# A change to a kernel

A Trainium2 kernel in raw Bass. Each change is traced through the code before it is run; then its result is given, and at the end why.

## The inputs

From the reference program:

~~~python
kernel_name = 'mk_seq_preln_d1_jaxref_r4_61c83c'
_drawn_inputs = setup_inputs
def setup_inputs(seed: int=0):
    np.random.seed(seed)
    _w = jnp.asarray
    def _L0_attn_setup():
        import jax, jax.numpy as jnp
        import numpy as np
        D_MODEL = 256
        N_HEADS = 16
        D_HEAD = D_MODEL // N_HEADS
        B, T = (2, 512)
        EPS = 1e-05
        key = jax.random.key(seed)
        ks = jax.random.split(key, 5)
        s = 1.0 / np.sqrt(D_MODEL)
        return {'x': jax.random.normal(ks[0], (B, T, D_MODEL), dtype=jnp.float32), 'W_q': jax.random.normal(ks[1], (D_MODEL, D_MODEL), dtype=jnp.float32) * s, 'W_k': jax.random.normal(ks[2], (D_MODEL, D_MODEL), dtype=jnp.float32) * s, 'W_v': jax.random.normal(ks[3], (D_MODEL, D_MODEL), dtype=jnp.float32) * s, 'W_o': jax.random.normal(ks[4], (D_MODEL, D_MODEL), dtype=jnp.float32) * s, 'gn_weight': jnp.ones((D_MODEL,), dtype=jnp.float32), 'gn_bias': jnp.zeros((D_MODEL,), dtype=jnp.float32)}
    _L0_attn_in = _L0_attn_setup()
    def _L0_ffn_setup():
        import jax, jax.numpy as jnp
        import numpy as np
        E = 8
        TOPK = 2
        PRIME = 11
        HASH_OFF = 7919
        N_SHARED = 1
        key = jax.random.key(seed)
        ks = jax.random.split(key, 8)
        B, T, C, Hs, Hr = (4, 2048, 256, 512, 256)
        sc = lambda k, shape, fan: jax.random.normal(k, shape, jnp.float32) * fan ** (-0.5)
        return {'x': jax.random.normal(ks[0], (B, T, C), jnp.float32), 't_emb': jax.random.normal(ks[1], (B, C), jnp.float32), 'sw1': sc(ks[2], (C, Hs), C), 'sb1': jnp.zeros((Hs,), jnp.float32), 'sw3': sc(ks[3], (C, Hs), C), 'sb3': jnp.zeros((Hs,), jnp.float32), 'sw2': sc(ks[4], (Hs, C), Hs), 'sb2': jnp.zeros((C,), jnp.float32), 'w1': sc(ks[5], (E, C, Hr), C), 'b1': jnp.zeros((E, Hr), jnp.float32), 'w2': sc(ks[6], (E, Hr, C), Hr), 'b2': jnp.zeros((E, C), jnp.float32)}
    _L0_ffn_in = _L0_ffn_setup()
    _d = {'L0_attn_x': _L0_attn_in['x'], 'L0_attn_W_q': _L0_attn_in['W_q'], 'L0_attn_W_k': _L0_attn_in['W_k'], 'L0_attn_W_v': _L0_attn_in['W_v'], 'L0_attn_W_o': _L0_attn_in['W_o'], 'L0_attn_gn_weight': _L0_attn_in['gn_weight'], 'L0_attn_gn_bias': _L0_attn_in['gn_bias'], 'L0_ffn_t_emb': _L0_ffn_in['t_emb'], 'L0_ffn_sw1': _L0_ffn_in['sw1'], 'L0_ffn_sb1': _L0_ffn_in['sb1'], 'L0_ffn_sw3': _L0_ffn_in['sw3'], 'L0_ffn_sb3': _L0_ffn_in['sb3'], 'L0_ffn_sw2': _L0_ffn_in['sw2'], 'L0_ffn_sb2': _L0_ffn_in['sb2'], 'L0_ffn_w1': _L0_ffn_in['w1'], 'L0_ffn_b1': _L0_ffn_in['b1'], 'L0_ffn_w2': _L0_ffn_in['w2'], 'L0_ffn_b2': _L0_ffn_in['b2']}
    _x0 = _d['L0_attn_x']
    _d['L0_attn_x'] = jax.random.normal(jax.random.fold_in(jax.random.key(seed), 1), (4, 1024, 256), dtype=_x0.dtype)
    del _x0
    return _d
def setup_inputs(seed=0):
    import zlib
    import numpy as np
    out = dict(_drawn_inputs(seed))
    spreads = {'L0_attn_gn_weight': (1.0, 0.2),
     'L0_attn_gn_bias': (0.0, 0.1),
     'L0_ffn_sb1': (0.0, 0.375),
     'L0_ffn_sb3': (0.0, 0.393),
     'L0_ffn_sb2': (0.0, 0.1),
     'L0_ffn_b1': (0.0, 0.503),
     'L0_ffn_b2': (0.0, 0.341)}
    factors = {}
    for name, (base, spread) in spreads.items():
        noise = np.random.default_rng([zlib.crc32(name.encode()), seed]).standard_normal(out[name].shape)
        drawn = base * np.exp(spread * noise) if base else spread * noise
        out[name] = jnp.asarray(drawn.astype(out[name].dtype))
    for name, factor in factors.items():
        out[name] = (out[name] * factor).astype(out[name].dtype)
    return out
~~~

## The kernel

This version passes the check below. Parts that the changes do not touch are left out, as marked.

~~~python
from contextlib import ExitStack
import concourse.bass as bass
from concourse import mybir
F32 = mybir.dt.float32
F32R = mybir.dt.float32r
ALU = mybir.AluOpType
ACT = mybir.ActivationFunctionType
P = 128
NBATCH, T, D = 4, 1024, 256
CB = D // P
NH, DH = 16, 16
EPS = 1e-5
SUPER = 256
NSUP = T // SUPER
TILES = SUPER // P
CH = 64
CPS = SUPER // CH
CPB = T // CH
GROUPS = NH * DH // P
PAIRS = 4
NE = 8
HS, HR = 512, 256
MS, MR = HS // P, HR // P
HALF = T // 2
ORDER = [NE - 1] + list(range(NE - 1))
MASK_COLS = dict(ident=(0, P), blockmask=(P, 2 * P), headmean=(2 * P, 3 * P), causal=(3 * P, 3 * P + CH),
                  parity=(3 * P + CH, 3 * P + CH + 2))
MASK_W = 3 * P + CH + 2
class SplitWeight:
    def __init__(self, nc, ctx, name, shape, lo_first=False):
        if not lo_first:
            self.hi = ctx.enter_context(nc.sbuf_tensor(name + "_hi", shape, F32R))
        with nc.sbuf_tensor(name + "_raw", shape, F32) as self.raw:
            pass
        self.lo = ctx.enter_context(nc.sbuf_tensor(name + "_lo", shape, F32R))
        if lo_first:
            self.hi = ctx.enter_context(nc.sbuf_tensor(name + "_hi", shape, F32R))
# ... lines 38 to 40 left out
def ahead(b, s, k):
    return b + (s + k) // NSUP, (s + k) % NSUP
def moe_retention(nc, xa, xs, wattn, gnw, gnb, sw1, sw3, sw2, w1, w2, sb1, sb3, b1, sb2, b2, decay, masks, out):
    x1_dram = nc.dram_tensor("x1_scratch", [NBATCH, P, NE * D], F32).ap()
    last = NBATCH - 1
    with ExitStack() as ctx:
        def sem(name):
            return ctx.enter_context(nc.semaphore(name))
        banks = [ctx.enter_context(nc.psum_tensor(f"bank{i}", [P, 512], F32)) for i in range(8)]
        p_bank, s_bank, y_bank = banks[0:2], banks[2], banks[3:5]
# ... lines 51 to 57 stand in the diff
        sw1_split = SplitWeight(nc, ctx, "sw1", [P, CB, HS])
        sw3_split = SplitWeight(nc, ctx, "sw3", [P, CB, HS])
        wo_split = SplitWeight(nc, ctx, "wo", [P, 1, CB, D])
        msk = sb("msk", [P, MASK_W])
# ... lines 62 to 85 left out
        with ExitStack() as phase1:
            def sb1_(name, shape, dt=F32):
                return sb(name, shape, dt, phase1)
            y0 = sb1_("y0", [P, GROUPS, SUPER])
            yT = sb1_("yT", [P, GROUPS, T])
            yn = sb1_("yn", [P, GROUPS, T])
            yhi = sb1_("yhi", [P, GROUPS, T], F32R)
            ylo = sb1_("ylo", [P, GROUPS, T], F32R)
            xin = [sb1_(f"xin{i}", [P, TILES, D]) for i in range(NSUP)]
            dec = sb1_("dec", [P, 2, GROUPS, T])
# ... lines 96 to 105 stand in the diff
                vtok[i] = sb1_(f"vtok{i}", [P, TILES, GROUPS, P])
                vexp[i] = sb1_(f"vexp{i}", [P, CPS, GROUPS * PAIRS, 32])
            pm = [sb1_(f"pm{i}", [P, 2 * PAIRS, CH]) for i in range(2)]
            state = [sb1_(f"state{i}", [P, GROUPS, P]) for i in range(2)]
        gf2 = sb("gf2", [P, HALF])
        ehi = [sb(f"ehi{i}", [P, MR, 2 * P], F32R) for i in range(4)]
        elo = [sb(f"elo{i}", [P, MR, 2 * P], F32R) for i in range(4)]
        ghi1 = sb("ghi1", [P, MS, HALF], F32R)
        glo1 = sb("glo1", [P, MS, HALF], F32R)
        xl = sb("xl", [P, NE, D])
        w1_split = SplitWeight(nc, ctx, "w1", [P, NE, CB, HR], lo_first=True)
        x2hi = sb("x2hi", [P, CB, T + P], F32R)
        x2lo = sb("x2lo", [P, CB, T + P], F32R)
        sw2_split = SplitWeight(nc, ctx, "sw2", [P, MS, D])
        w2_split = SplitWeight(nc, ctx, "w2", [P, NE, MR, D])
        ghi = [sb("ghi0", [P, MS, HALF], F32R), ghi1]
        glo = [sb("glo0", [P, MS, HALF], F32R), glo1]
        sil = [sb(f"sil{i}", [P, HALF]) for i in range(2)]
# ... lines 124 to 131 stand in the diff
        wo_hi, wo_lo = wo_split.hi[:, 0], wo_split.lo[:, 0]
        x_landed = [sem(f"x_landed{i}") for i in range(NSUP)]
        w_landed = [sem(f"w{n}_landed") for n in "qkvo"]
        dec0_landed, dec_landed, msk_landed, gn_landed = (sem(n) for n in ("dec0_landed", "dec_landed", "msk_landed", "gn_landed"))
        xres_landed, x1_stored = sem("xres_landed"), sem("x1_stored")
        whi_ready, wlo_ready, cleared, half_set = (sem(n) for n in ("whi_ready", "wlo_ready", "cleared", "half_set"))
        dve_passed, pool_passed = sem("dve_passed"), sem("pool_passed")
# ... lines 139 to 148 stand in the diff
            sem(n) for n in ("y_stats", "gn_aggr", "gn_mean", "gn_dev", "gn_sq", "gn_e", "gn_var"))
        gn_ve, gn_rstd, gn_a, gn_ma, gn_ready = (sem(n) for n in ("gn_ve", "gn_rstd", "gn_a", "gn_ma", "gn_ready"))
        yn_ready, yhi_ready, ylo_ready, o_done, x1_ready = (
            sem(n) for n in ("yn_ready", "yhi_ready", "ylo_ready", "o_done", "x1_ready"))
        w2_landed = sem("w2_landed")
        c2_landed, bias_landed, xl_landed, xr_landed, stored = (
            sem(n) for n in ("c2_landed", "bias_landed", "xl_landed", "xr_landed", "stored"))
        w1_landed, w1_hi, w1_lo = sem("w1_landed"), sem("w1_hi"), sem("w1_lo")
        sw2_landed, sw2_hi, w2_hi, w2_lo = sem("sw2_landed"), sem("sw2_hi"), sem("w2_hi"), sem("w2_lo")
        bias_ready, bias_part = sem("bias_ready"), sem("bias_part")
        ln2_stats, ln2_aggr, ln2_var, ln2_rstd, xn2_ready = (
            sem(n) for n in ("ln2_stats", "ln2_aggr", "ln2_var", "ln2_rstd", "xn2_ready"))
        t2_done, x2hi_ready, x2lo_ready = sem("t2_done"), sem("x2hi_ready"), sem("x2lo_ready")
# ... lines 162 to 167 left out
        def _(sp):
# ... lines 169 to 228 left out
        def _(pe):
            def split_product(o, w, x, first=True, last=True):
                n = len(w)
                for c in range(n):
                    for j, (l, r) in enumerate(((0, 0), (1, 0), (0, 1))):
                        mm = nc.tensor.matmul(o, w[c][l], x[c][r], start=first and c == 0 and j == 0,
                                              stop=last and c == n - 1 and j == 2)
                return mm
            def transpose_x(b, s):
# ... lines 238 to 242 left out
                for c in range(CB):
                    for t in range(TILES):
                        mm = nc.tensor.transpose(bank[:, c * SUPER + t * P:c * SUPER + (t + 1) * P],
                                                 xin[s][:, t, c * P:(c + 1) * P], ident)
                mm.then_inc(t_done, 1)
            def project(b, s):
# ... lines 249 to 252 left out
                for i, (bank, done) in enumerate(((b_bank, q_done), (c_bank, k_done))):
# ... lines 254 to 261 left out
                    for g in range(GROUPS):
                        w = [(wqkv_split.hi[:, i, c, g * P:(g + 1) * P], wqkv_split.lo[:, i, c, g * P:(g + 1) * P]) for c in range(CB)]
                        mm = split_product(bank[:, g * SUPER:(g + 1) * SUPER], w, x)
# ... lines 265 to 269 left out
                for t in range(TILES):
                    w = [(xhi[:, c, t * P:(t + 1) * P], xlo[:, c, t * P:(t + 1) * P]) for c in range(CB)]
                    mm = split_product(a_bank[:, t * D:(t + 1) * D], w, [(wqkv_split.hi[:, 2, c, :], wqkv_split.lo[:, 2, c, :]) for c in range(CB)])
                mm.then_inc(v_done, 1)
            def k_by_tokens(b, s):
                h = b * NSUP + s
                pe.wait_ge(kT_ready, h + 1)
                pe.wait_ge(qT_ready, h + 1)
                for t in range(TILES):
                    for g in range(GROUPS):
                        o = (t * GROUPS + g) * P
                        mm = nc.tensor.transpose(b_bank[:, o:o + P], kT[s % 2][:, g, t * P:(t + 1) * P], ident)
                mm.then_inc(kt_done, 1)
            def scores(b, s, c):
# ... lines 284 to 295 stand in the diff
                m = s * CPS + c
                if not (isinstance(n, int) and n < 2):
                    pe.wait_ge(y_copied, n - 1)
# ... lines 299 to 307 left out
                for g in range(GROUPS):
                    for p in range(PAIRS):
                        mm = nc.tensor.matmul(y_bank[c % 2][32 * p:32 * p + 32, g * CH:(g + 1) * CH],
# ... lines 311 to 318 left out
                for g in range(GROUPS):
                    mm = nc.tensor.matmul(s_bank[:, g * P:(g + 1) * P], ktok[s % 2][lo:lo + CH, t, g, :],
# ... lines 321 to 323 left out
            def head_means(b):
                pe.wait_ge(kT_ready, (b + 1) * NSUP if isinstance(b, int) and b == last else b * NSUP + (NSUP + 2))
                pe.wait_ge(gn_aggr, b + 1)
                nc.tensor.matmul(c_bank[:, 0:GROUPS], headmean, y_mv[:, :, 0], start=True, stop=True).then_inc(gn_mean, 1)
# ... lines 328 to 330 left out
            def output(b, j, bank):
# ... lines 332 to 335 left out
                for i in range(2):
                    at = (2 * j + i) * P
                    w = [(yhi[:, c, at:at + P], ylo[:, c, at:at + P]) for c in range(CB)]
                    mm = split_product(bank[:, i * D:(i + 1) * D], w, [(wo_hi[:, c, :], wo_lo[:, c, :]) for c in range(CB)])
                mm.then_inc(o_done, 1)
            def step(b, s, norm=False, out=False):
                static = isinstance(b, int)
                g = b * NSUP + s
                more = [not (static and g + k >= NBATCH * NSUP) for k in range(3)]
                if more[1]:
                    project(*ahead(b, s, 1))
                for c in range(CPS):
                    if c == 0:
                        scores(b, s, 0)
                    if c + 1 < CPS:
# ... lines 351 to 380 stand in the diff
                    pe.wait_ge(x2lo_ready, b * 4 + 2)
                elif i == 1:
                    pe.wait_ge(x2lo_ready, b * 4 + 4)
                x = [(x2hi[:, c, half * HALF:(half + 1) * HALF], x2lo[:, c, half * HALF:(half + 1) * HALF]) for c in range(CB)]
                for w13, bank, done, read in ((sw1_split, h1_bank, h1_done, sil_ready), (sw3_split, h3_bank, h3_done, gf_ready)):
                    if i >= 2:
                        pe.wait_ge(read, b * 8 + (i - 1))
                    w = [(w13.hi[:, c, m * P:(m + 1) * P], w13.lo[:, c, m * P:(m + 1) * P]) for c in range(CB)]
                    split_product(bank[m % 2][:], w, x).then_inc(done, 1)
            def expert(b, q):
# ... lines 391 to 397 left out
                for m in range(MR):
                    w = [(w1_split.hi[:, e, c, m * P:(m + 1) * P], w1_split.lo[:, e, c, m * P:(m + 1) * P]) for c in range(CB)]
                    mm = split_product(e_bank[q % 4][:, m * 2 * P:(m + 1) * 2 * P], w, x)
                mm.then_inc(e_done, 1)
            def slot(b, s):
# ... lines 403 to 406 left out
                half, at = s // 4, slice(s % 4 * P, (s % 4 + 1) * P)
# ... lines 408 to 417 left out
                split_product(o_bank[s % 2][:, 0:D], g, w).then_inc(slot_done, 1)
            def experts(b, more):
                for q in range(3):
                    expert(b, q)
                for q in range(3, NE):
                    expert(b, q)
# ... lines 424 to 431 stand in the diff
            transpose_x(0, 0)
            transpose_x(0, 1)
            project(0, 0)
# ... lines 435 to 437 left out
            with pe.Fori(0, NBATCH - 1) as b:
                step(b, 2)
                step(b, 3)
                step(b + 1, 0, norm=True)
# ... lines 442 to 458 stand in the diff
            pe.wait_ge(w2_lo, 3)
            with pe.Fori(0, last) as b:
                experts(b, True)
                for i in range(2 * MS):
# ... lines 463 to 465 left out
        def _(act):
# ... lines 467 to 470 left out
            def copy_v(b, s):
# ... lines 472 to 476 left out
                for f in range(2):
                    for h2 in range(2):
                        last = nc.scalar.activation(dst[64 * h2:64 * h2 + 64, :, f, :, h2, :],
                                                    src[64 * f:64 * f + 64, :, :, h2, :], ACT.Copy)
                last.then_inc(v_copied, 1)
            def copy_k(b, s):
# ... lines 483 to 497 stand in the diff
                if s == 0 and c == 0 and not (isinstance(b, int) and b == 0):
                    act.wait_ge(y0_moved, b)
                dst = y0[:, :, c * CH:(c + 1) * CH] if s == 0 else yT[:, :, (s * CPS + c) * CH:(s * CPS + c + 1) * CH]
                nc.scalar.activation(dst,
                                     y_bank[c % 2][:, 0:GROUPS * CH].rearrange("p (g i) -> p g i", g=GROUPS),
                                     ACT.Copy).then_inc(y_copied, 1)
            def normalise_y(b):
                act.wait_ge(gn_ready, b + 1)
                act.wait_ge(y0_moved, b + 1)
                for g in range(GROUPS):
                    nc.scalar.activation(yn[:, g, :].rearrange("p (s k u) -> p s k u", s=NE, k=CPB),
                                         yT[:, g, :].rearrange("p (k s u) -> p s k u", s=NE, k=CPB),
                                         ACT.Identity, bias=y_b[:, g:g + 1], scale=y_a[:, g:g + 1]).then_inc(yn_ready, 1)
            def high_y(b, g):
                act.wait_ge(yn_ready, b * GROUPS + (g + 1))
                nc.scalar.activation(yhi[:, g, :], yn[:, g, :], ACT.Copy).then_inc(yhi_ready, 1)
            def step(b, s, norm=False, out=False):
                static = isinstance(b, int)
# ... lines 516 to 543 stand in the diff
                es = slice(part * NE // 2, (part + 1) * NE // 2)
                nc.scalar.activation(w1_split.hi[:, es], w1_split.raw[:, es], ACT.Copy).then_inc(w1_hi, 1)
            def high_w2(part):
                if part == 0:
# ... lines 548 to 561 stand in the diff
                if i >= 2:
                    act.wait_ge(gf_ready, b * 8 + (i - 1))
                nc.scalar.activation(sil[i % 2][:], h1_bank[i % 2][:], ACT.Silu, bias=s1b[:, m:m + 1]).then_inc(sil_ready, 1)
            def high_gate(b, i):
                act.wait_ge(gf_ready, b * 8 + (i + 1))
                nc.scalar.activation(ghi[i // MS][:, i % MS, :], gf[i % 3][:], ACT.Copy).then_inc(ghi_ready, 1)
            def experts(b, more):
                for q in range(NE):
# ... lines 570 to 578 left out
                    ge.then_inc(gelu_ready, 1)
                    act.wait_ge(gelu_ready, b * NE + (q + 1))
                    nc.scalar.activation(ehi[expert_buffer(e)][:], hf[q % 2][:], ACT.Copy).then_inc(ehi_ready, 1)
# ... lines 582 to 589 stand in the diff
                act.wait_ge(w_landed[i], 16)
                nc.scalar.activation(wqkv_split.hi[:, i], wqkv_split.raw[:, i], ACT.Copy).then_inc(whi_ready, 1)
                if i == 1:
                    high_x(0, 0)
# ... lines 594 to 602 stand in the diff
            act.wait_ge(sw13_landed, 32)
            for w in (sw1_split, sw3_split):
                nc.scalar.activation(w.hi[:], w.raw[:], ACT.Copy).then_inc(sw13_hi, 1)
            step(0, 1)
            with act.Fori(0, NBATCH - 1) as b:
                step(b, 2)
                step(b, 3)
                step(b + 1, 0, norm=True)
# ... lines 611 to 633 stand in the diff
            act.wait_ge(x1_stored, NBATCH * 16)
            with act.Fori(0, last) as b:
                experts(b, True)
                for i in range(2 * MS):
# ... lines 638 to 642 left out
        def _(dve):
            def passed(s, value):
                dve.wait_ge(s, value)
                dve.sem_inc(dve_passed, 1)
# ... lines 647 to 658 left out
            def ln_apply(b, s):
                h = b * NSUP + s
                dve.wait_ge(ln_rstd, h + 1)
                for t in range(TILES):
# ... lines 663 to 676 stand in the diff
                nc.vector.tensor_tensor(xlo[:].rearrange("p c t -> p (c t)"), t_bank(h)[:],
                                        xhi[:].rearrange("p c t -> p (c t)").bitcast(F32), ALU.subtract).then_inc(xlo_ready, 1)
            def decay_qk(b, s, i):
# ... lines 680 to 682 left out
                nc.vector.tensor_tensor(dst[s % 2][:], bank[:].rearrange("p (g t) -> p g t", g=GROUPS),
                                        dec[:, i, :, s * SUPER:(s + 1) * SUPER], ALU.mult).then_inc(ready, 1)
# ... lines 685 to 706 left out
            def gn_spread(b):
                dve.wait_ge(gn_mean, b + 1)
                nc.vector.tensor_copy(y_mh[:], c_bank[:, 0:GROUPS])
                nc.vector.tensor_tensor(y_d[:], c_bank[:, 0:GROUPS], y_mv[:, :, 0], ALU.subtract).then_inc(gn_dev, 1)
                dve.wait_ge(gn_dev, b + 1)
                nc.vector.tensor_tensor(y_dd[:], y_d[:], y_d[:], ALU.mult).then_inc(gn_sq, 1)
                dve.wait_ge(gn_sq, b + 1)
                nc.vector.tensor_tensor(y_e[:], y_dd[:], y_mv[:, :, 1], ALU.add).then_inc(gn_e, 1)
            def gn_eps(b):
                dve.wait_ge(gn_var, b + 1)
                nc.vector.tensor_scalar(y_ve[:], c_bank[:, 8:8 + GROUPS], EPS, None, ALU.add).then_inc(gn_ve, 1)
            def gn_affine(b):
                dve.wait_ge(gn_rstd, b + 1)
                nc.vector.tensor_tensor(y_a[:], y_r[:], gn_w[:], ALU.mult).then_inc(gn_a, 1)
                dve.wait_ge(gn_a, b + 1)
                nc.vector.tensor_tensor(y_ma[:], y_mh[:], y_a[:], ALU.mult).then_inc(gn_ma, 1)
                dve.wait_ge(gn_ma, b + 1)
                nc.vector.tensor_tensor(y_b[:], gn_b[:], y_ma[:], ALU.subtract).then_inc(gn_ready, 1)
            def low_y(b, g):
                dve.wait_ge(yhi_ready, b * GROUPS + (g + 1))
                nc.vector.tensor_tensor(ylo[:, g, :], yn[:, g, :], yhi[:, g, :].bitcast(F32), ALU.subtract).then_inc(ylo_ready, 1)
            def residual(b, j, bank):
                if j == 0:
                    dve.wait_ge(xres_landed, (b + 1) * 16)
                dve.wait_ge(o_done, b * 4 + (j + 1))
                part = xres[:, 2 * j:2 * j + 2, :].rearrange("p s d -> p (s d)")
                nc.vector.tensor_tensor(part, bank[:], part, ALU.add).then_inc(x1_ready, 1)
            def step(b, s, norm=False, out=False):
                static = isinstance(b, int)
                g = b * NSUP + s
                more = [not (static and g + k >= NBATCH * NSUP) for k in range(3)]
# ... lines 738 to 741 left out
                if more[2]:
                    ln_sums(*ahead(b, s, 2))
                if more[1]:
                    decay_qk(*ahead(b, s, 1), 0)
# ... lines 746 to 793 stand in the diff
                for t in range(4):
                    bs = nc.vector.bn_stats(ln2_st[:, t, :], xl[:, 4 * half + t, :])
                bs.then_inc(ln2_stats, 1)
                passed(ln2_stats, b * 2 + (half + 1))
# ... lines 798 to 800 left out
                dve.wait_ge(ln2_aggr, b * 2 + (half + 1))
                nc.vector.tensor_scalar(ln2_ve[:], ln2_mv[:, :, 1], EPS, None, ALU.add).then_inc(ln2_var, 1)
            def ln2_apply(b, half):
                dve.wait_ge(ln2_rstd, b * 2 + (half + 1))
                for t in range(4):
# ... lines 806 to 821 stand in the diff
                    dve.wait_ge(glo_ready, b * 8 + (i - 2))
                dve.wait_ge(h3_done, b * 8 + (i + 1))
                dve.wait_ge(sil_ready, b * 8 + (i + 1))
                nc.vector.scalar_tensor_tensor(gf[i % 3][:], h3_bank[i % 2][:], s3b[:, m:m + 1], sil[i % 2][:],
                                               ALU.add, ALU.mult).then_inc(gf_ready, 1)
            def low_gate(b, i):
                half, m = i // MS, i % MS
# ... lines 829 to 840 left out
            def experts(b, more):
# ... lines 842 to 844 left out
                for q in range(2, NE):
                    if more and q in (2, 4):
                        ln2_sums(b + 1, q // 2 - 1)
                    low_expert(b, q)
                    if more and q in (2, 4):
# ... lines 850 to 857 stand in the diff
                dve.wait_ge(*hi_done)
                nc.vector.scalar_tensor_tensor(w.flat(w.lo, first, end), w.flat(w.raw, first, end), scale,
                                               w.flat(w.hi, first, end).bitcast(F32), ALU.mult, ALU.subtract).then_inc(w2_lo, 1)
            for i in range(2):
                nc.vector.memset(vexp[i][:], 0.0).then_inc(cleared, 1)
# ... lines 863 to 865 left out
            def low_w(i):
# ... lines 867 to 869 left out
                nc.vector.tensor_tensor(lo, raw, hi.bitcast(F32), ALU.subtract).then_inc(wlo_ready, 1)
# ... lines 871 to 874 left out
            low_w(2)
            dve.wait_ge(msk_landed, 16)
            dve.wait_ge(dec0_landed, 16)
# ... lines 878 to 885 stand in the diff
            step(0, 0)
            step(0, 1)
            with dve.Fori(0, NBATCH - 1) as b:
                step(b, 2)
                step(b, 3)
                step(b + 1, 0, norm=True)
                step(b + 1, 1, out=True)
            step(NBATCH - 1, 2)
            step(NBATCH - 1, 3)
# ... lines 895 to 905 stand in the diff
            low_y(last, 1)
            low_gate(0, 1)
# ... lines 908 to 920 stand in the diff
                low_gate(0, i - 1)
            with dve.Fori(0, last) as b:
                experts(b, True)
                for i in range(2 * MS):
# ... lines 925 to 929 left out
        def _(pool):
            def passed(s, value):
                pool.wait_ge(s, value)
                pool.sem_inc(pool_passed, 1)
# ... lines 934 to 939 left out
            def move_y0(b):
                if not (isinstance(b, int) and b == 0):
# ... lines 942 to 952 stand in the diff
                    move_y0(b)
            def ln2_power(b, half):
                pool.wait_ge(ln2_var, b * 2 + (half + 1))
# ... lines 956 to 974 left out
            def slot_bias_means():
                passed(bias_part, NE + 1)
                nc.gpsimd.tensor_scalar(slot_bias[:], slot_bias[:], 0.25, None, ALU.mult).then_inc(bias_part, 1)
                pool.wait_ge(bias_part, NE + 2)
                nc.gpsimd.tensor_tensor(slot_bias[:], slot_bias[:], sbias[:].unsqueeze(1).broadcast_to([P, NE, D]),
# ... lines 980 to 989 stand in the diff
                low_w(w, sw13_hi, i + 1, 0, CB, sw13_lo)
            with pool.Fori(0, NBATCH - 1) as b:
# ... lines 992 to 1009 left out
def constants():
# ... lines 1011 to 1022 left out
    masks[:, slice(*MASK_COLS["causal"])] = np.tile(time[None, :] >= time[:, None], (2, 1))
# ... lines 1024 to 1063 left out
~~~

## The check

Each version is built for the chip and then run in the instruction-level simulator with its race detector on. The run must end, and the outputs must be finite and agree with the reference within bounds. A version can fail by a data race, a semaphore race, a deadlock, NaN or inf, wrong values, a read of memory that it has not written, or a refusal by the build. The simulator fills memory that was never written with NaN and refuses most reads of bytes that still belong to an earlier tile.

## Change 1, to the kernel above

~~~diff
--- before.py
+++ after.py
@@ -51,7 +51,6 @@
         a_bank, b_bank, c_bank = banks[5:8]
         last_out_bank = (c_bank, y_bank[0], y_bank[1], s_bank)
         h1_bank, h3_bank = (a_bank, p_bank[0]), (b_bank, p_bank[1])
-        t2_bank = (a_bank, b_bank, p_bank[0], p_bank[1])
         e_bank, o_bank = (*y_bank, a_bank, b_bank), (s_bank, c_bank)
         def sb(name, shape, dt=F32, stack=ctx):
             return stack.enter_context(nc.sbuf_tensor(name, shape, dt))
@@ -96,10 +95,12 @@
             wqkv_split = SplitWeight(nc, phase1, "wqkv", [P, 3, CB, D])
             xhi = sb1_("xhi", [P, CB, SUPER], F32R)
             xlo = sb1_("xlo", [P, CB, SUPER], F32R)
-            qexp, keo, qT, kT, ktok, vtok, vexp = ([None, None] for _ in range(7))
+            qexp_hi, qexp_lo, keo_hi, keo_lo, qT, kT, ktok, vtok, vexp = ([None, None] for _ in range(9))
             for i in range(2):
-                qexp[i] = sb1_(f"qexp{i}", [P, CPS, GROUPS, PAIRS, CH])
-                keo[i] = sb1_(f"keo{i}", [P, CPS, GROUPS, 2, CH])
+                qexp_hi[i] = sb1_(f"qexp_hi{i}", [P, CPS, GROUPS, PAIRS, CH], F32R)
+                qexp_lo[i] = sb1_(f"qexp_lo{i}", [P, CPS, GROUPS, PAIRS, CH], F32R)
+                keo_hi[i] = sb1_(f"keo_hi{i}", [P, CPS, GROUPS, 2, CH], F32R)
+                keo_lo[i] = sb1_(f"keo_lo{i}", [P, CPS, GROUPS, 2, CH], F32R)
                 qT[i] = sb1_(f"qT{i}", [P, GROUPS, SUPER])
                 kT[i] = sb1_(f"kT{i}", [P, GROUPS, SUPER])
                 ktok[i] = sb1_(f"ktok{i}", [P, TILES, GROUPS, P])
@@ -124,8 +125,14 @@
         gf = [sb("gf0", [P, HALF]), sb("gf1", [P, HALF]), gf2]
         def const(name):
             return msk[:, slice(*MASK_COLS[name])]
+        def by_chunks(a):
+            return a[:].rearrange("p g (c j) -> p c g j", c=CPS)
         def t_bank(h):
             return p_bank[0] if isinstance(h, int) and h == 1 else a_bank
+        def t2_bank(b, j):
+            if isinstance(b, int) and b == 0:
+                return (a_bank, b_bank, c_bank, c_bank)[j]
+            return (a_bank, b_bank, p_bank[0], p_bank[1])[j]
         def expert_buffer(e):
             return 3 if e == NE - 1 else e % 3
         ident, blockmask, headmean, causal, parity = (const(n) for n in ("ident", "blockmask", "headmean", "causal", "parity"))
@@ -139,10 +146,10 @@
         ln_stats, ln_aggr, ln_var, ln_rstd, xn_ready = (sem(n) for n in ("ln_stats", "ln_aggr", "ln_var", "ln_rstd", "xn_ready"))
         t_done, xhi_ready, xlo_ready = sem("t_done"), sem("xhi_ready"), sem("xlo_ready")
         q_done, k_done, v_done, kt_done = (sem(n) for n in ("q_done", "k_done", "v_done", "kt_done"))
-        keo_ready, y0_moved = sem("keo_ready"), sem("y0_moved")
+        keo_hi_ready, keo_ready, y0_moved = sem("keo_hi_ready"), sem("keo_ready"), sem("y0_moved")
         sw13_landed, sw13_hi, sw13_lo = sem("sw13_landed"), sem("sw13_hi"), sem("sw13_lo")
-        qT_ready, kT_ready, v_copied, ktok_copied, qexp_ready = (
-            sem(n) for n in ("qT_ready", "kT_ready", "v_copied", "ktok_copied", "qexp_ready"))
+        qT_ready, kT_ready, v_copied, ktok_copied, qexp_hi_ready, qexp_lo_ready = (
+            sem(n) for n in ("qT_ready", "kT_ready", "v_copied", "ktok_copied", "qexp_hi_ready", "qexp_lo_ready"))
         sc_done, pm_ready, y_done, y_copied, s_done, s_ready = (
             sem(n) for n in ("sc_done", "pm_ready", "y_done", "y_copied", "s_done", "s_ready"))
         y_stats, gn_aggr, gn_mean, gn_dev, gn_sq, gn_e, gn_var = (
@@ -284,12 +291,13 @@
                 n = (b * NSUP + s) * CPS + c
                 if c == 0:
                     pe.wait_ge(keo_ready, b * NSUP + (s + 1))
-                    pe.wait_ge(qexp_ready, b * NSUP + (s + 1))
+                    pe.wait_ge(qexp_lo_ready, (b * NSUP + (s + 1)) * PAIRS)
                 if not (isinstance(n, int) and n < 2):
                     pe.wait_ge(pm_ready, n - 1)
                 for g in range(GROUPS):
-                    mm = nc.tensor.matmul(p_bank[c % 2][:, g * PAIRS * CH:(g + 1) * PAIRS * CH],
-                                          keo[s % 2][:, c, g, :, :], qexp[s % 2][:, c, g, :, :], start=True, stop=True)
+                    mm = split_product(p_bank[c % 2][:, g * PAIRS * CH:(g + 1) * PAIRS * CH],
+                                       [(keo_hi[s % 2][:, c, g, :, :], keo_lo[s % 2][:, c, g, :, :])],
+                                       [(qexp_hi[s % 2][:, c, g, :, :], qexp_lo[s % 2][:, c, g, :, :])])
                 mm.then_inc(sc_done, 1)
             def retain(b, s, c):
                 n = (b * NSUP + s) * CPS + c
@@ -351,30 +359,41 @@
                         scores(b, s, c + 1)
                     elif more[1]:
                         k_by_tokens(*ahead(b, s, 1))
-                    if out and c == CPS - 1:
+                    if out and c >= 2:
                         output(b - 1, c, c_bank)
                     retain(b, s, c)
                     if c == 0 and more[2]:
                         transpose_x(*ahead(b, s, 2))
-                    if c == 0 and not more[1]:
-                        transpose_x2(0, 0)
+                    if norm and c == 0:
+                        head_means(b - 1)
                     if norm and c == 1:
-                        head_means(b - 1)
-                    if norm and c == 2:
                         head_vars(b - 1)
-                    if out and c < CPS - 1:
+                    if out and c < 2:
                         output(b - 1, c, c_bank)
+                    if not more[1]:
+                        if c == 0:
+                            for j in range(3):
+                                transpose_x2(0, j)
+                        if c == 2:
+                            transpose_x2(0, 3)
+                            pe.wait_ge(c2_landed, 48)
+                            pe.wait_ge(sw13_lo, 2)
+                            shared(0, 0)
                 if out:
                     pe.wait_ge(x1_ready, b * 4)
-            def transpose_x2(b, half):
-                if not (isinstance(b, int) and b == 0) and half == 0:
+            def transpose_x2(b, j):
+                half, c = j // CB, j % CB
+                if isinstance(b, int) and b == 0:
+                    if j == 3:
+                        pe.wait_ge(x2lo_ready, 3)
+                elif j == 0:
                     pe.wait_ge(gelu_ready, b * NE)
-                pe.wait_ge(xn2_ready, b * 2 + (half + 1))
-                for c in range(CB):
-                    for t in range(4):
-                        mm = nc.tensor.transpose(t2_bank[2 * half + c][:, t * P:(t + 1) * P],
-                                                 xl[:, 4 * half + t, c * P:(c + 1) * P], ident)
-                    mm.then_inc(t2_done, 1)
+                if c == 0:
+                    pe.wait_ge(xn2_ready, b * 2 + (half + 1))
+                for t in range(4):
+                    mm = nc.tensor.transpose(t2_bank(b, j)[:, t * P:(t + 1) * P],
+                                             xl[:, 4 * half + t, c * P:(c + 1) * P], ident)
+                mm.then_inc(t2_done, 1)
             def shared(b, i):
                 half, m = i // MS, i % MS
                 if i == 0:
@@ -424,8 +443,8 @@
                     slot(b, q - 3)
                 slot(b, NE - 3)
                 if more:
-                    transpose_x2(b + 1, 0)
-                    transpose_x2(b + 1, 1)
+                    for j in range(4):
+                        transpose_x2(b + 1, j)
                 slot(b, NE - 2)
                 slot(b, NE - 1)
             pe.wait_ge(msk_landed, 16)
@@ -442,17 +461,15 @@
                 step(b + 1, 1, out=True)
             step(NBATCH - 1, 2)
             step(NBATCH - 1, 3)
-            transpose_x2(0, 1)
+            pe.wait_ge(x2lo_ready, 4)
             head_means(last)
-            pe.wait_ge(c2_landed, 48)
-            pe.wait_ge(sw13_lo, 2)
-            shared(0, 0)
+            shared(0, 1)
             head_vars(last)
-            for i in range(1, MS):
+            for i in range(2, MS + 1):
                 shared(0, i)
             for j in range(4):
                 output(last, j, last_out_bank[j])
-            for i in range(MS, 2 * MS):
+            for i in range(MS + 1, 2 * MS):
                 shared(0, i)
             pe.wait_ge(x1_ready, NBATCH * 4)
             pe.wait_ge(w1_lo, 4)
@@ -483,15 +500,14 @@
                 h = b * NSUP + s
                 act.wait_ge(kt_done, h + 1)
                 nc.scalar.activation(ktok[s % 2][:].rearrange("p t g n -> p (t g n)"), b_bank[:], ACT.Copy).then_inc(ktok_copied, 1)
-            def spread_q(b, s, pairs):
-                h = b * NSUP + s
-                if 0 in pairs:
-                    act.wait_ge(qT_ready, h + 1)
-                for p in pairs:
+            def spread_q(b, s):
+                h = b * NSUP + s
+                act.wait_ge(qT_ready, h + 1)
+                for p in range(PAIRS):
                     at = slice(32 * p, 32 * p + 32)
-                    cp = nc.scalar.activation(qexp[s % 2][at, :, :, p, :], qT[s % 2][at].rearrange("p g (c i) -> p c g i", c=CPS), ACT.Copy)
-                if PAIRS - 1 in pairs:
-                    cp.then_inc(qexp_ready, 1)
+                    cp = nc.scalar.activation(qexp_hi[s % 2][at, :, :, p, :], qT[s % 2][at].rearrange("p g (c i) -> p c g i", c=CPS),
+                                              ACT.Copy)
+                cp.then_inc(qexp_hi_ready, 1)
             def copy_y(b, s, c):
                 n = (b * NSUP + s) * CPS + c
                 act.wait_ge(y_done, n + 1)
@@ -516,28 +532,32 @@
                 g = b * NSUP + s
                 more = [not (static and g + k >= NBATCH * NSUP) for k in range(3)]
                 if more[1]:
+                    spread_q(*ahead(b, s, 1))
                     copy_v(*ahead(b, s, 1))
                 copy_y(b, s, 0)
                 if more[2]:
                     high_x(*ahead(b, s, 2))
                 if not more[1]:
+                    high_x2(0, 0)
+                    high_x2(0, 1)
                     high_w1(0)
-                    high_x2(0, 0)
-                if more[1]:
-                    spread_q(*ahead(b, s, 1), (0, 1))
                 copy_y(b, s, 1)
-                if more[1]:
-                    spread_q(*ahead(b, s, 1), (2, 3))
+                if not more[1]:
+                    high_x2(0, 2)
                 copy_y(b, s, 2)
+                if norm:
+                    normalise_y(b - 1)
                 if more[1]:
                     copy_k(*ahead(b, s, 1))
                 else:
-                    high_w1(1)
+                    high_x2(0, 3)
+                    silu(0, 0)
                 copy_y(b, s, 3)
                 if norm:
-                    normalise_y(b - 1)
                     for g in range(GROUPS):
                         high_y(b - 1, g)
+                if not more[1]:
+                    high_w1(1)
             def high_w1(part):
                 if part == 0:
                     act.wait_ge(w1_landed, 16)
@@ -548,14 +568,13 @@
                     act.wait_ge(w2_landed, 16)
                 es = slice(part * NE // 2, (part + 1) * NE // 2)
                 nc.scalar.activation(w2_split.hi[:, es], w2_split.raw[:, es], ACT.Copy, scale=0.25).then_inc(w2_hi, 1)
-            def high_x2(b, half):
-                for c in range(CB):
-                    j = 2 * half + c
-                    act.wait_ge(t2_done, b * 4 + (j + 1))
-                    cp = nc.scalar.activation(x2hi[:, c, half * HALF:(half + 1) * HALF], t2_bank[j][:], ACT.Copy)
-                    if half == 0:
-                        cp = nc.scalar.activation(x2hi[:, c, T:T + P], t2_bank[j][:, 0:P], ACT.Copy)
-                    cp.then_inc(x2hi_ready, 1)
+            def high_x2(b, j):
+                half, c = j // CB, j % CB
+                act.wait_ge(t2_done, b * 4 + (j + 1))
+                cp = nc.scalar.activation(x2hi[:, c, half * HALF:(half + 1) * HALF], t2_bank(b, j)[:], ACT.Copy)
+                if half == 0:
+                    cp = nc.scalar.activation(x2hi[:, c, T:T + P], t2_bank(b, j)[:, 0:P], ACT.Copy)
+                cp.then_inc(x2hi_ready, 1)
             def silu(b, i):
                 m = i % MS
                 act.wait_ge(h1_done, b * 8 + (i + 1))
@@ -582,8 +601,8 @@
                     if q == 1:
                         high_gate(b, 2 * MS - 1)
                 if more:
-                    high_x2(b + 1, 0)
-                    high_x2(b + 1, 1)
+                    for j in range(4):
+                        high_x2(b + 1, j)
             for i in range(3):
                 act.dma_start(wqkv_split.raw[:, i], wattn[:, i]).then_inc(w_landed[i], 16)
             for i in range(3):
@@ -594,9 +613,9 @@
             act.wait_ge(v_done, 1)
             high_x(0, 1)
             copy_k(0, 0)
-            act.wait_ge(cleared, 4)
+            act.wait_ge(cleared, 6)
             copy_v(0, 0)
-            spread_q(0, 0, range(PAIRS))
+            spread_q(0, 0)
             act.wait_ge(w_landed[3], 16)
             nc.scalar.activation(wo_hi, wo_split.raw[:, 0], ACT.Copy).then_inc(whi_ready, 1)
             step(0, 0)
@@ -611,23 +630,21 @@
                 step(b + 1, 1, out=True)
             step(NBATCH - 1, 2)
             step(NBATCH - 1, 3)
-            high_x2(0, 1)
-            silu(0, 0)
+            silu(0, 1)
             normalise_y(last)
-            silu(0, 1)
+            silu(0, 2)
             high_gate(0, 0)
             high_y(last, 0)
-            silu(0, 2)
+            silu(0, 3)
             high_y(last, 1)
             high_gate(0, 1)
-            silu(0, 3)
+            silu(0, 4)
             high_gate(0, 2)
             high_gate(0, 3)
             act.wait_ge(sw2_landed, 16)
             nc.scalar.activation(sw2_split.hi[:], sw2_split.raw[:], ACT.Copy, scale=0.5).then_inc(sw2_hi, 1)
             high_w2(0)
             high_w2(1)
-            silu(0, 4)
             for i in range(5, 8):
                 silu(0, i)
                 high_gate(0, i - 1)
@@ -663,14 +680,20 @@
                     ts = nc.vector.tensor_scalar(xin[s][:, t, :], xin[s][:, t, :], ln_mv[:, t, 0:1], ln_r[:, t:t + 1],
                                                  ALU.subtract, ALU.mult)
                 ts.then_inc(xn_ready, 1)
-            def spread_k(b, s, odd):
-                h = b * NSUP + s
-                if odd == 0:
-                    dve.wait_ge(kT_ready, h + 1)
-                k = kT[s % 2][:].rearrange("p g (c j) -> p c g j", c=CPS)
-                ts = nc.vector.tensor_scalar(keo[s % 2][:, :, :, odd, :], k, parity[:, odd:odd + 1], None, ALU.mult)
-                if odd:
-                    ts.then_inc(keo_ready, 1)
+            def spread_k_hi(b, s):
+                h = b * NSUP + s
+                dve.wait_ge(kT_ready, h + 1)
+                for odd in range(2):
+                    ts = nc.vector.tensor_scalar(keo_hi[s % 2][:, :, :, odd, :], by_chunks(kT[s % 2]), parity[:, odd:odd + 1], None, ALU.mult)
+                ts.then_inc(keo_hi_ready, 1)
+            def spread_k_lo(b, s):
+                dve.wait_ge(keo_hi_ready, b * NSUP + (s + 1))
+                for odd in range(2):
+                    for g in range(GROUPS):
+                        tt = nc.vector.scalar_tensor_tensor(keo_lo[s % 2][:, :, g, odd, :], by_chunks(kT[s % 2])[:, :, g, :],
+                                                            parity[:, odd:odd + 1], keo_hi[s % 2][:, :, g, odd, :].bitcast(F32),
+                                                            ALU.mult, ALU.subtract)
+                tt.then_inc(keo_ready, 1)
             def low_x(b, s):
                 h = b * NSUP + s
                 dve.wait_ge(xhi_ready, h + 1)
@@ -746,48 +769,52 @@
                     decay_qk(*ahead(b, s, 1), 1)
                 if more[2]:
                     ln_apply(*ahead(b, s, 2))
-                if out:
-                    for g in range(GROUPS):
-                        low_y(b - 1, g)
                 mask_scores(b, s, 0)
                 if more[1]:
-                    spread_k(*ahead(b, s, 1), 0)
+                    spread_k_hi(*ahead(b, s, 1))
                 mask_scores(b, s, 1)
                 mask_state(b, s, 0)
                 early = more[1] and not more[2]
                 if more[2]:
                     low_x(*ahead(b, s, 2))
+                if norm:
+                    gn_spread(b - 1)
+                if out:
+                    residual(b - 1, 0, c_bank)
                 if early:
                     ln2_sums(0, 0)
                 if not more[1]:
                     low_x2(0, 0)
-                if out:
-                    residual(b - 1, 0, c_bank)
+                    low_x2(0, 1)
                 mask_scores(b, s, 2)
                 mask_state(b, s, 1)
                 if norm:
-                    gn_spread(b - 1)
+                    gn_eps(b - 1)
                 if out:
                     residual(b - 1, 1, c_bank)
-                if more[1]:
-                    spread_k(*ahead(b, s, 1), 1)
                 if early:
                     ln2_apply(0, 0)
+                if not more[1]:
+                    low_x2(0, 2)
+                if more[1]:
+                    spread_k_lo(*ahead(b, s, 1))
                 mask_scores(b, s, 3)
+                if norm:
+                    gn_affine(b - 1)
+                if out:
+                    residual(b - 1, 2, c_bank)
                 mask_state(b, s, 2)
                 if early:
                     ln2_sums(0, 1)
-                if norm:
-                    gn_eps(b - 1)
-                if out:
-                    residual(b - 1, 2, c_bank)
-                if norm:
-                    gn_affine(b - 1)
+                if not more[1]:
+                    low_x2(0, 3)
                 if out:
                     residual(b - 1, 3, c_bank)
                 mask_state(b, s, 3)
                 if early:
                     ln2_apply(0, 1)
+                if not more[1]:
+                    gate(0, 0)
             def ln2_sums(b, half):
                 if half == 0:
                     dve.wait_ge(xl_landed, (b + 1) * 16)
@@ -806,16 +833,15 @@
                     ts = nc.vector.tensor_scalar(xl[:, 4 * half + t, :], xl[:, 4 * half + t, :], ln2_mv[:, t, 0:1], ln2_r[:, t:t + 1],
                                                  ALU.subtract, ALU.mult)
                 ts.then_inc(xn2_ready, 1)
-            def low_x2(b, half):
-                for c in range(CB):
-                    j = 2 * half + c
-                    dve.wait_ge(x2hi_ready, b * 4 + (j + 1))
-                    at = slice(half * HALF, (half + 1) * HALF)
-                    tt = nc.vector.tensor_tensor(x2lo[:, c, at], t2_bank[j][:], x2hi[:, c, at].bitcast(F32), ALU.subtract)
-                    if half == 0:
-                        tt = nc.vector.tensor_tensor(x2lo[:, c, T:T + P], t2_bank[j][:, 0:P], x2hi[:, c, T:T + P].bitcast(F32),
-                                                     ALU.subtract)
-                    tt.then_inc(x2lo_ready, 1)
+            def low_x2(b, j):
+                half, c = j // CB, j % CB
+                dve.wait_ge(x2hi_ready, b * 4 + (j + 1))
+                at = slice(half * HALF, (half + 1) * HALF)
+                tt = nc.vector.tensor_tensor(x2lo[:, c, at], t2_bank(b, j)[:], x2hi[:, c, at].bitcast(F32), ALU.subtract)
+                if half == 0:
+                    tt = nc.vector.tensor_tensor(x2lo[:, c, T:T + P], t2_bank(b, j)[:, 0:P], x2hi[:, c, T:T + P].bitcast(F32),
+                                                 ALU.subtract)
+                tt.then_inc(x2lo_ready, 1)
             def gate(b, i):
                 m = i % MS
                 if i >= 3:
@@ -850,8 +876,8 @@
                         ln2_apply(b + 1, q // 2 - 1)
                     add_slot(b, q - 2)
                 if more:
-                    low_x2(b + 1, 0)
-                    low_x2(b + 1, 1)
+                    for j in range(4):
+                        low_x2(b + 1, j)
                 add_slot(b, NE - 2)
                 add_slot(b, NE - 1)
             def low_w2(w, hi_done, scale, first, end):
@@ -878,8 +904,8 @@
             decay_qk(0, 0, 0)
             decay_qk(0, 0, 1)
             low_x(0, 1)
-            spread_k(0, 0, 0)
-            spread_k(0, 0, 1)
+            spread_k_hi(0, 0)
+            spread_k_lo(0, 0)
             low_w(3)
             dve.wait_ge(gn_landed, 32)
             dve.wait_ge(dec_landed, 16)
@@ -895,11 +921,9 @@
             y_sums(last, NSUP - 1)
             gn_channels(last)
             gn_spread(last)
-            low_x2(0, 1)
+            gate(0, 1)
             gn_eps(last)
-            gate(0, 0)
             gn_affine(last)
-            gate(0, 1)
             low_gate(0, 0)
             low_y(last, 0)
             gate(0, 2)
@@ -908,13 +932,13 @@
             gate(0, 3)
             low_gate(0, 2)
             low_gate(0, 3)
+            gate(0, 4)
             low_w2(sw2_split, (sw2_hi, 1), 0.5, 0, MS)
             residual(last, 0, last_out_bank[0])
             residual(last, 1, last_out_bank[1])
             low_w2(w2_split, (w2_hi, 1), 0.25, 0, NE // 2)
             residual(last, 2, last_out_bank[2])
             residual(last, 3, last_out_bank[3])
-            gate(0, 4)
             low_w2(w2_split, (w2_hi, 2), 0.25, NE // 2, NE)
             for i in range(5, 8):
                 gate(0, i)
@@ -942,11 +966,29 @@
                     passed(yn_ready, b * GROUPS)
                 passed(y_copied, b * CPB + CPS)
                 nc.gpsimd.tensor_copy(yT[:, :, 0:SUPER], y0[:]).then_inc(y0_moved, 1)
+            def low_y(b, g):
+                passed(yhi_ready, b * GROUPS + (g + 1))
+                nc.gpsimd.tensor_tensor(ylo[:, g, :], yn[:, g, :], yhi[:, g, :].bitcast(F32), ALU.subtract).then_inc(ylo_ready, 1)
+            def spread_q_low(b, s):
+                h = b * NSUP + s
+                passed(qexp_hi_ready, h + 1)
+                for p in range(PAIRS):
+                    if p or not (isinstance(h, int) and h == 0):
+                        pool.wait_ge(qexp_lo_ready, h * PAIRS + p)
+                    at = slice(32 * p, 32 * p + 32)
+                    nc.gpsimd.tensor_tensor(qexp_lo[s % 2][at, :, :, p, :], by_chunks(qT[s % 2])[at],
+                                            qexp_hi[s % 2][at, :, :, p, :].bitcast(F32), ALU.subtract).then_inc(qexp_lo_ready, 1)
             def step(b, s, norm=False, out=False):
                 static = isinstance(b, int)
                 g = b * NSUP + s
+                if out:
+                    low_y(b - 1, 0)
                 if not (static and g + 2 >= NBATCH * NSUP):
                     ln_power(*ahead(b, s, 2))
+                if out:
+                    low_y(b - 1, 1)
+                if not (static and g + 1 >= NBATCH * NSUP):
+                    spread_q_low(*ahead(b, s, 1))
                 if norm:
                     gn_power(b - 1)
                 if s == 1:
@@ -980,10 +1022,14 @@
                                         ALU.add).then_inc(bias_ready, 1)
             nc.gpsimd.memset(minus_half[:], -0.5).then_inc(half_set, 1)
             pool.wait_ge(half_set, 1)
+            def clear_q(i):
+                for q in (qexp_hi[i], qexp_lo[i]):
+                    nc.gpsimd.memset(q[:], 0.0).then_inc(cleared, 1)
+            clear_q(0)
             ln_power(0, 0)
             ln_power(0, 1)
-            for i in range(2):
-                nc.gpsimd.memset(qexp[i][:], 0.0).then_inc(cleared, 1)
+            clear_q(1)
+            spread_q_low(0, 0)
             step(0, 0)
             step(0, 1)
             for i, w in enumerate((sw1_split, sw3_split)):
~~~

### Trace

1. Hunks in order.
 - `t2_bank` becomes a function: batch 0 uses a, b, c, c banks; later batches use a, b, p0, p1.
 - `qexp`/`keo` become hi/lo pairs in F32R. New semaphores are `keo_hi_ready`, `qexp_hi_ready` and `qexp_lo_ready`.
 - `scores` uses `split_product`.
 - The PE step reorders `output`, `head_means` and `head_vars`. In the last step it runs four x2 transposes and `shared(0, 0)`. The tail starts at `shared(0, 1)`.
 - ACT: `spread_q` is whole, `high_x2` goes per j, and `silu(0, 0)` moves into the last step, between `copy_y` 2 and 3.
 - DVE: `spread_k_hi`/`spread_k_lo`, `low_x2` per j, the group-norm work moved, and `gate(0, 0)` moved into the last step.
 - Pool gains `low_y` and `spread_q_low`, and its clears are now four, so `cleared` totals 6.

2. Space. One qexp part is 4·2·4·64·4 = 8192 B and one keo part is 4·2·2·64·4 = 4096 B. Four of each make 49152 B against 24576 B before. Phase 1 is entered on an `ExitStack`, and the later buffers reuse its bytes. Offsets from the start of phase 1:
 - y0 0, yT 2048, yn 10240, yhi 18432, ylo 26624, xin 34816, dec 43008, wqkv hi 59392, wqkv lo 65536, xhi 71680, xlo 73728
 - qexp_hi0 75776, qexp_lo0 83968, keo_hi0 92160, keo_lo0 96256, qT0 100352, kT0 102400, ktok0 104448, vtok0 106496, vexp0 108544
 - qexp_hi1 112640, qexp_lo1 120832, keo_hi1 129024, keo_lo1 133120, qT1 137216, kT1 139264, ktok1 141312, vtok1 143360, vexp1 145408
 - pm0 149504, pm1 151552, state0 153600, state1 154624, end 155648

 The old end was 131072.

3. Later buffers, from the same base: gf2 0, ehi 2048, elo 10240, ghi1 18432, glo1 26624, xl 34816, w1 raw/lo 43008, w1 hi 59392, x2hi 75776, x2lo 84992, sw2 hi 94208, sw2 raw/lo 98304, w2 hi 102400, w2 raw/lo 118784, ghi0 135168, glo0 143360, sil0 151552, sil1 153600, gf0 155648, gf1 157696, end 159744. That end exceeds 155648, so the peak is unchanged and space is no new problem. The alignment of xl on xin and of w1 raw on dec supports the sums.

4. Which later buffers are written while phase 1 still runs? x2hi covers 75776 to 84992 and x2lo 84992 to 94208. Both lie on qexp_hi0, qexp_lo0 and keo_hi0. In step(3, 3) `s % 2` is 1, so set 0 was last read by scores(3, 2, 3). ACT writes x2hi only after `act.wait_ge(t2_done, ...)`. Those transposes follow that scores call on PE, and matmuls complete in program order. DVE follows through `x2hi_ready`. This overlap is ordered.

5. `gate(0, 0)` writes gf0 at 155648, past every phase 1 buffer. It is harmless there.

6. `silu(0, 0)` writes `sil[i % 2]`, which is sil0 at 151552 to 153600. pm1 has shape [P, 8, 64], 2048 B, at 151552 to 153600: the same bytes. In the old layout pm and state ended at 131072, so sil0 lay clear. Is pm1 still in use when ACT writes? `silu` waits on `h1_done` >= 1. That comes from `shared(0, 0)`, issued on PE at c == 2 after `scores(3, 3, 3)` and `retain(3, 3, 2)`. Chunk 3 is the odd one. The pairing of `pm` with c % 2 sits in left-out lines, but two buffers, with `scores` waiting for `pm_ready` n - 1, fit only alternation. DVE `mask_scores(b, s, 3)` fills pm1, and PE `retain(3, 3, 3)` at the next c reads it.

7. Does anything order those? PE: `shared(0, 0)` is before `retain(3, 3, 3)`, so `h1_done` = 1 can be met before that read starts. DVE: `mask_scores` 3 follows `low_x2(0, 2)`. PE's `pe.wait_ge(x2lo_ready, 3)` covers only `low_x2(0, 2)`, not the mask that follows. ACT then runs `high_x2(0, 3)` and `silu(0, 0)` before `copy_y` 3, the only ACT wait that follows retain 3. So ACT's sil0 write has no edge with DVE's pm1 write or with PE's pm1 read. The overlap follows from the fixed layout, and no schedule supplies the missing edge.

8. If the mask lands second, `gate(0, 0)` reads masked scores as `sil[0]`. If the silu lands second, retain 3 reads silu values. Either way wrong numbers could follow, but the unordered accesses come first.

9. `silu(0, 1)` writes sil1, on state0 and state1. It runs after `copy_y` 3, and PE waits for `x2lo_ready` 4. `low_x2(0, 3)` precedes `mask_state(b, s, 3)` on DVE, so that wait does not cover what that call may write. Whether that call writes at the last chunk is left out. It is a lesser second suspect.

10. Deadlock around the new order? In step(3, 3), PE at c == 0 waits for `xn2_ready` 2. DVE gives it at the end of step(3, 2) by `ln2_apply(0, 1)`, and from PE that needs nothing after retain(3, 2, 3). At c == 2, `x2lo_ready` 3 needs `high_x2(0, 2)`, which follows `copy_y` 1, and retain 1 is already issued. `silu(0, 0)` needs nothing after c == 2. No cycle there.

11. Norm step: `head_means` at c == 0 feeds `gn_spread` before mask 2. `head_vars` at c == 1 follows scores 2. `normalise_y` needs `gn_affine`, which follows mask 3, fed by scores 3 issued before retain 2. Pool's `spread_q_low` precedes `gn_power` and waits only for ACT's `spread_q` at the start of the step. This chain closes.

12. Out step: `output(b - 1, 3)` precedes retain 3 and presumably needs `residual` 2, which DVE runs before `mask_state` 2. That residual depends on scores 3 and output 2, both issued earlier.

13. Operands. Pool touches only SBUF in `spread_q_low` and `low_y`. `keo_lo` is made from kT and keo_hi, both SBUF and both starting at partition 0. `cleared` >= 6 matches DVE's two clears plus Pool's four. `qexp_lo_ready` gains PAIRS per step, and PE waits for `(h + 1) * PAIRS`, so the counts agree.

14. PSUM: `shared(0, 0)` writes a_bank and b_bank after `x2lo_ready` 2, once both earlier transposes have been read. The second c_bank transpose waits for `x2lo_ready` 3, so its bank is also free.

15. Forecast: the grown phase 1 slides pm1 under sil0 while `silu(0, 0)` moves ahead of the last retain. The race detector should report unordered ACT against DVE or PE accesses at offset 151552. This ranks above the sil1/state suspicion and above wrong values.

Verdict before the run: it fails with a data race (chance of passing: 6 in 100).

### Result

The version was refused by the build.

~~~text
AssertionError: memset: ap has dtype dt.float32r, which MEMSET cannot write (the compiler back end fails NEFF generation with NCC_IXCG864, an ISA check); memset a float32 bitcast of the access pattern instead, ap.bitcast(dt.float32), which fills it with the constant's float32 bits (a float32r matmul truncates the low 12 mantissa bits of whatever the tile holds)
  line 1106, in kernel: moe_retention(nc, out=out, **args)
  line 953, in moe_retention: @block.gpsimd
  line 1028, in _: clear_q(0)
  line 1027, in clear_q: nc.gpsimd.memset(q[:], 0.0).then_inc(cleared, 1)
~~~

## Trying a fix

The message refuses a `memset` whose access pattern has dtype float32r. Its kernel line is `nc.gpsimd.memset(q[:], 0.0).then_inc(cleared, 1)` in `clear_q`, reached from `clear_q(0)`. The change allocates `qexp_hi` and `qexp_lo` with `F32R`, where the former `qexp` used the F32 default, and clears all four through this one line. The build stops at the first call, so `clear_q(1)` would meet the same refusal. A repair can write the same zero bytes through an F32 view while the buffers keep `F32R` for `split_product`. The shared line in `clear_q` mends all four clears and leaves the `cleared` total at 6. The printed DVE memset clears `vexp`, whose `sb1_` default is F32, and the one of `minus_half` was accepted earlier in the same block, so neither needs the bitcast.

~~~diff
--- before.py
+++ after.py
@@ -1025,5 +1025,5 @@
             def clear_q(i):
                 for q in (qexp_hi[i], qexp_lo[i]):
-                    nc.gpsimd.memset(q[:], 0.0).then_inc(cleared, 1)
+                    nc.gpsimd.memset(q[:].bitcast(F32), 0.0).then_inc(cleared, 1)
             clear_q(0)
             ln_power(0, 0)
~~~

The F32 view fills the same bytes with zero, so the refusal should go, with no change in space or counts. It probably uncovers a second fault: `silu(0, 0)` writes `sil0` at 151552, the bytes of `pm1`, with no wait on the last `retain` or `mask_scores`. Steps 6 and 7 of the trace hold on the printed layout. A data race is therefore the likelier end of this run. Chance of passing: 10 in 100.

The patched version failed with a data race.

~~~text
RaceCondition: Serialization hazard (Pool instruction with Q7 core 0 reading SBUF partitions 96-111 then Pool instruction with Q7 core 6 reading SBUF partitions 96-111): the earlier instruction is Pool instruction #16 and engine Pool is only synchronized with Pool instructions through #15 when the current instruction issues; two Q7 cores both reading, or both writing, the same 16 SBUF partitions at the same time can corrupt data and hang the Pool engine (seen on trn2 hardware). Make the Pool engine wait for the earlier instruction's completion before it issues the current one.
Earlier instruction:
[cut]
~~~

### A second try, on top of the first

The dtype refusal is gone; a race it hid now shows. The message, cut before naming instructions, has core 0 reading partitions 96-111 in Pool instruction #16, then core 6 reading them with Pool synchronized only through #15. Cores count from the operand's start, so #16 fits `spread_q_low` at p = 3, where `at` is 96 to 127. Each p waits for the one before, but nothing follows the last; the next call, likely the full-width one in `ln_power`, starts unordered. A final wait for `(h + 1) * PAIRS` inside `spread_q_low` covers every caller. Recounting the layout also leaves `sil0` and `pm1` both at 151552: `silu(0, 0)` before `copy_y` 3 has no edge after `retain` 3. Behind that copy, `y_done` likely supplies one, so that moved call is also mended.

~~~diff
--- before.py
+++ after.py
@@ -552,5 +552,4 @@
                 else:
                     high_x2(0, 3)
-                    silu(0, 0)
                 copy_y(b, s, 3)
                 if norm:
@@ -558,4 +557,5 @@
                         high_y(b - 1, g)
                 if not more[1]:
+                    silu(0, 0)
                     high_w1(1)
             def high_w1(part):
@@ -979,4 +979,5 @@
                     nc.gpsimd.tensor_tensor(qexp_lo[s % 2][at, :, :, p, :], by_chunks(qT[s % 2])[at],
                                             qexp_hi[s % 2][at, :, :, p, :].bitcast(F32), ALU.subtract).then_inc(qexp_lo_ready, 1)
+                pool.wait_ge(qexp_lo_ready, (h + 1) * PAIRS)
             def step(b, s, norm=False, out=False):
                 static = isinstance(b, int)
~~~

Pool now starts nothing behind p = 3 until that instruction has completed, and the awaited total is reached by its own increments, so no cycle arises. `silu(0, 0)` follows `copy_y` 3; `shared(0, 0)` and `retain` 3 need nothing from it, and `gate(0, 0)` is last in the DVE step. No count or space changes. What remains is an unordered access in left-out lines, such as a load into the shifted buffers. A pass is somewhat likelier than not. Chance of passing: 62 in 100.

The patched version passed the check.

The first run confirms the dtype cure. The second bears out the final wait after p = 3, but that `ln_power` starts next and `y_done` covers `retain` 3 rest on left-out lines. The patch cures the Pool hazard. No run tested the `silu(0, 0)` move alone, so that race is unproven; the move gives up its overlap with chunk 3. Giving `sil0` finished set 0 bytes could keep it. The patched version was not run on a chip.

## Why change 1 failed

The rule for MEMSET comes from the message: it cannot write float32r, and a float32 bitcast serves. The passing kernel was protected because `qexp` was allocated with the default `dt=F32`.

The Trainium skill's GPSIMD engine reference says that consecutive Pool instructions are not a barrier between Q7 cores. In a compute instruction the cores are counted from the operand's start partition, so equal partitions need not mean equal cores. No `spread_q_low` stood in the passing kernel; its printed spread of q ran on ACT.

On a chip. The build refuses this version, so no program exists and nothing reaches a chip.

The trace in hindsight. Step 13 stopped short. It took the clears only as a count ("`cleared` >= 6 matches") and did not ask whether a memset may write the new dtype. The printed code showed an operand changed from F32 to `F32R`. The rule of that one instruction had to be asked; other instructions in the passing kernel do write `F32R`, so the dtype alone is not refused.

Steps 11 and 13 also passed `spread_q_low` on its waits and its memory. Neither asked which Q7 core serves a slice that does not start at partition 0, nor what orders the last slice before the next Pool instruction.

Steps 6 and 7 named a race between `silu(0, 0)` and the last use of `pm1`. The shared bytes hold on a recount, and the missing edge follows if `pm` alternates with the chunk. It is likely a real further fault, but no run showed it, and the patched version moves the call. Step 9's suspicion of `sil1` is weaker: `shared(0, 1)` follows `head_means(last)`, which waits for `gn_aggr`. DVE likely gives that in `gn_channels(last)`, after its last `mask_state`, but the increment is in left-out lines. Step 15 was wrong to rank a race first, since a build refusal precedes any simulation.

To carry over. When a change turns a cleared F32 buffer into float32r, check the memset that clears it as an operand of its own, not only its semaphore count. MEMSET cannot write float32r there, and a float32 bitcast serves, even where other instructions write float32r directly. When Pool work is cut into partition slices, count the cores from each slice's start, and put a wait or an explicit drain behind any slice, the last one too, before a Pool instruction that also reads, or also writes, its partitions through another core.
